# A change to a kernel

A Trainium2 kernel in raw Bass. Each change is traced through the code before it is run; then its result is given, and at the end why.

## The reference

~~~python
import numpy as np
import jax
import jax.numpy as jnp
def _softmax(x, axis=-1):
    return jax.nn.softmax(x, axis=axis)
def _gelu(x):
    return jax.nn.gelu(x, approximate=True)
def _silu(x):
    return jax.nn.silu(x)
def _sigmoid(x):
    return jax.nn.sigmoid(x)
def _layernorm(x, axis=-1, eps=1e-05):
    m = jnp.mean(x, axis=axis, keepdims=True)
    v = jnp.var(x, axis=axis, keepdims=True)
    return (x - m) / jnp.sqrt(v + eps)
def _scatter_add(tgt, idx, src, axis=0):
    return tgt.at[idx].add(src)
def _segment_sum(src, seg, n):
    return jax.ops.segment_sum(src, seg, n)
kernel_name = 'mk_gnn_resnorm_d1_gnn_r8_b0dc7f'
def setup_inputs(seed: int=0):
    np.random.seed(seed)
    _w = jnp.asarray
    def _rec_inputs():
        import jax
        import jax.numpy as jnp
        _gk = jax.random.key(seed)
        x = -0.000202 + 1 * jax.random.normal(jax.random.fold_in(_gk, 1), (12500, 64), jnp.float32)
        src = jax.random.randint(jax.random.fold_in(_gk, 2), (200000,), 0, 12500, jnp.int32)
        dst = jax.random.randint(jax.random.fold_in(_gk, 3), (200000,), 0, 12500, jnp.int32)
        _o = jnp.argsort(dst, stable=True)
        src = src[_o]
        dst = dst[_o]
        return (x, src, dst)
    x, src, dst = _rec_inputs()
    def _L0_gnn_setup():
        import jax, jax.numpy as jnp
        import numpy as np
        N_NODES = 12500
        N_EDGES = 150000
        HID = 64
        N_LAYERS = 3
        GAMMA = -0.45
        ZETA = 1.05
        key = jax.random.key(seed)
        ks = jax.random.split(key, 8)
        s = 0.05
        return {'features': jax.random.normal(ks[0], (N_NODES, HID), jnp.float32), 'nb_W': jax.random.normal(ks[1], (N_LAYERS, HID, HID), jnp.float32) * s, 'nb_b': jnp.zeros((N_LAYERS, HID), jnp.float32), 'self_W': jax.random.normal(ks[2], (N_LAYERS, HID, HID), jnp.float32) * s, 'self_b': jnp.zeros((N_LAYERS, HID), jnp.float32), 'att1_W': jax.random.normal(ks[3], (N_LAYERS, 2 * HID, HID), jnp.float32) * s, 'att1_b': jnp.zeros((N_LAYERS, HID), jnp.float32), 'att2_W': jax.random.normal(ks[4], (N_LAYERS, HID, 1), jnp.float32) * s, 'att2_b': jnp.zeros((N_LAYERS, 1), jnp.float32), 'row': jax.random.randint(ks[5], (N_EDGES,), 0, N_NODES, jnp.int32), 'col': jax.random.randint(ks[6], (N_EDGES,), 0, N_NODES, jnp.int32)}
    _L0_gnn_all = _L0_gnn_setup()
    _L0_gnn_in = {k: v for k, v in _L0_gnn_all.items() if k in ('nb_W', 'nb_b', 'self_W', 'self_b', 'att1_W', 'att1_b', 'att2_W', 'att2_b')}
    del _L0_gnn_all
    return {'x': x, 'src': src, 'dst': dst, 'L0_gnn_nb_W': _L0_gnn_in['nb_W'], 'L0_gnn_nb_b': _L0_gnn_in['nb_b'], 'L0_gnn_self_W': _L0_gnn_in['self_W'], 'L0_gnn_self_b': _L0_gnn_in['self_b'], 'L0_gnn_att1_W': _L0_gnn_in['att1_W'], 'L0_gnn_att1_b': _L0_gnn_in['att1_b'], 'L0_gnn_att2_W': _L0_gnn_in['att2_W'], 'L0_gnn_att2_b': _L0_gnn_in['att2_b']}
def reference(x, src, dst, L0_gnn_nb_W, L0_gnn_nb_b, L0_gnn_self_W, L0_gnn_self_b, L0_gnn_att1_W, L0_gnn_att1_b, L0_gnn_att2_W, L0_gnn_att2_b):
    import jax
    import jax.numpy as jnp
    def _L0_gnn_ref(features, nb_W, nb_b, self_W, self_b, att1_W, att1_b, att2_W, att2_b, row, col):
        import jax, jax.numpy as jnp
        import numpy as np
        N_NODES = 12500
        N_EDGES = 150000
        HID = 64
        N_LAYERS = 3
        GAMMA = -0.45
        ZETA = 1.05
        n = features.shape[0]
        x = features
        out = features
        for l in range(N_LAYERS):
            f1 = jax.nn.relu(x[row] @ nb_W[l] + nb_b[l])
            f2 = jax.nn.relu(x[col] @ self_W[l] + self_b[l])
            h = jax.nn.relu(jnp.concatenate([f1, f2], axis=1) @ att1_W[l] + att1_b[l])
            log_alpha = (h @ att2_W[l] + att2_b[l])[:, 0]
            mask = jnp.clip(jax.nn.sigmoid(log_alpha) * (ZETA - GAMMA) + GAMMA, 0.0, 1.0)
            rowsum = jax.ops.segment_sum(mask, row, num_segments=n) + 1e-06
            d_inv_sqrt = jnp.clip(rowsum ** (-0.5), 0.0, 10.0)
            vals = mask * d_inv_sqrt[row] * d_inv_sqrt[col]
            x = jax.ops.segment_sum(vals[:, None] * x[col], row, num_segments=n)
            out = out + x
        return out
    x = _layernorm(x + _L0_gnn_ref(x, L0_gnn_nb_W, L0_gnn_nb_b, L0_gnn_self_W, L0_gnn_self_b, L0_gnn_att1_W, L0_gnn_att1_b, L0_gnn_att2_W, L0_gnn_att2_b, src, dst), axis=-1)
    return x
_drawn_inputs = setup_inputs
def setup_inputs(seed=0):
    import zlib
    import numpy as np
    out = dict(_drawn_inputs(seed))
    spreads = {'L0_gnn_nb_b': (0.0, 0.8),
     'L0_gnn_self_b': (0.0, 0.8),
     'L0_gnn_att1_b': (0.0, 0.8),
     'L0_gnn_att2_b': (0.0, 0.8)}
    factors = {'L0_gnn_nb_W': 8.0, 'L0_gnn_self_W': 8.0, 'L0_gnn_att1_W': 8.0, 'L0_gnn_att2_W': 8.0}
    for name, (base, spread) in spreads.items():
        noise = np.random.default_rng([zlib.crc32(name.encode()), seed]).standard_normal(out[name].shape)
        drawn = base * np.exp(spread * noise) if base else spread * noise
        out[name] = jnp.asarray(drawn.astype(out[name].dtype))
    for name, factor in factors.items():
        out[name] = (out[name] * factor).astype(out[name].dtype)
    return out
~~~

## The kernel

This version passes the check below. Parts that the changes do not touch are left out, as marked.

~~~python
from contextlib import ExitStack
import concourse.bass as bass
from concourse import mybir
F32 = mybir.dt.float32
BF16 = mybir.dt.bfloat16
I32 = mybir.dt.int32
ALU = mybir.AluOpType
ACT = mybir.ActivationFunctionType
AX = mybir.AxisListType
ds = bass.ds
GAMMA, ZETA = -0.45, 1.05
PARTS = 128
def ceil_div(a, b):
    return -(-a // b)
class Steps:
    def __init__(self, sem, base=0):
        self.sem, self.base, self.n = sem, base, 0
    def mark(self, instruction):
        self.n += 1
        return instruction.then_inc(self.sem, 1)
    def wait(self, engine):
        engine.wait_ge(self.sem, self.base + self.n)
def build(nc, x, src, dst, nb_W, nb_b, self_W, self_b, att1_W, att1_b, att2_W, att2_b, out):
    NODES, HID = x.shape
    EDGES = src.shape[0]
    LAYERS = nb_W.shape[0]
    U = 8
    GRP = 4
    BLOCKS = ceil_div(NODES, PARTS)
    NODE_STEPS = ceil_div(BLOCKS, 2 * GRP)
    NB = NODE_STEPS * 2 * GRP
    FULL = NODES // PARTS
    LAST = NODES - FULL * PARTS
    EC = EDGES // PARTS
    EREST = EDGES - EC * PARTS
    SORT_STEPS = ceil_div(EC + (EREST > 0), 2 * U)
    ECP = SORT_STEPS * 2 * U
    EMPTY = ECP * PARTS - EDGES
    TILES = ceil_div(EDGES + BLOCKS * (PARTS - 1), 4 * U * PARTS) * 4 * U
    A_STEPS = TILES // (2 * U)
    B_STEPS = TILES // (4 * U)
    AHEAD = 4 * U
    SLOTS = max(TILES, ceil_div(EDGES + BLOCKS * (PARTS - 1) + EMPTY, PARTS))
    NONE = BLOCKS + 1
    TABLE = NB * PARTS
    ctx = ExitStack()
    with ctx:
        def sb(name, shape, dt):
            return ctx.enter_context(nc.sbuf_tensor(name, shape, dt))
        def sem(name):
            return ctx.enter_context(nc.semaphore(name))
        def two(name):
            return [sem(f"{name}{h}") for h in range(2)]
        slot_table = nc.dram_tensor("slot_table", (PARTS * SLOTS, 2), I32, kind="Internal").ap()
        qx_table = nc.dram_tensor("qx_table", (TABLE, 2 * HID), F32, kind="Internal").ap()
        y_table = nc.dram_tensor("y_table", (TABLE, HID), F32, kind="Internal").ap()
        kept_x = nc.dram_tensor("kept_x", (A_STEPS * PARTS, U * HID), F32, kind="Internal").ap()
        iota_i = sb("iota_i", [PARTS, PARTS], I32)
        iota_b = sb("iota_b", [PARTS, PARTS], BF16)
        iota_f = sb("iota_f", [PARTS, PARTS], F32)
# ... lines 61 to 63 left out
        after = sb("after", [PARTS, PARTS], BF16)
        before_f = sb("before_f", [PARTS, PARTS], F32)
        ident_b = sb("ident_b", [PARTS, PARTS], BF16)
        ident_f = sb("ident_f", [PARTS, PARTS], F32)
        zeros_b = sb("zeros_b", [PARTS, 512], BF16)
# ... lines 69 to 72 left out
        x_cur = sb("x_cur", [PARTS, NB, HID], F32)
        total = sb("total", [PARTS, NB, HID], F32)
        acc = sb("acc", [PARTS, NB, HID], F32)
        p3 = sb("p3", [PARTS, NB * 3 * HID], BF16)
        p3v = p3[:, :].rearrange("p (b s d) -> p b s d", s=3, d=HID)
# ... lines 78 to 80 left out
        stat = sb("stat", [PARTS, 4, NB], F32)
        row_lo = sb("row_lo", [PARTS, TILES + AHEAD], BF16)
        col_lo = sb("col_lo", [PARTS, TILES + AHEAD], BF16)
        col_hi = sb("col_hi", [PARTS, TILES + AHEAD], BF16)
        col_id = sb("col_id", [PARTS, TILES + AHEAD], I32)
        mask = sb("mask", [PARTS, TILES + AHEAD], F32)
        block_of = sb("block_of", [1, TILES], I32)
# ... lines 88 to 103 left out
        b2_all = sb("b2_all", [PARTS, LAYERS], F32)
        w_cur = sb("w_cur", [HID, 2 * HID], F32)
# ... lines 106 to 109 left out
        b2_cur = sb("b2_cur", [PARTS, 1], F32)
        def ring(name, shape, dt):
            return [sb(f"{name}{h}", shape, dt) for h in range(2)]
        onehot = ring("onehot", [PARTS, U, PARTS], BF16)
        onehot_t = ring("onehot_t", [PARTS, U, PARTS], BF16)
        index = ring("index", [PARTS, U], I32)
        pay = ring("pay", [PARTS, U, 2], I32)
        got = ring("got", [PARTS, U, 2 * HID], F32)
        hidden = ring("hidden", [PARTS, U, HID], F32)
        small = ring("small", [PARTS, 5, U], F32)
# ... lines 120 to 123 left out
        g_edge = ring("g_edge", [PARTS, 2, U], F32)
        g_weighted = sb("g_weighted", [PARTS, U, PARTS], F32)
        k_edge = ring("k_edge", [PARTS, 3, U], F32)
        k_weighted = sb("k_weighted", [PARTS, U, PARTS], F32)
        k_x = ring("k_x", [PARTS, U, HID], F32)
        k_d = sb("k_d", [PARTS, 2, U], F32)
        x_t = ring("x_t", [HID, GRP * PARTS], F32)
        f_t = [k_weighted[:, h * GRP:(h + 1) * GRP, :].rearrange("p g m -> p (g m)") for h in range(2)]
        qx = ring("qx", [PARTS, GRP, 2 * HID], F32)
        rest = [hidden[h][:, :, :].rearrange("p (w g) d -> p w g d", w=2) for h in range(2)]
        cnt = sb("cnt", [PARTS, 4], F32)
        cnt_i = sb("cnt_i", [PARTS, 2], I32)
        cnt_w = sb("cnt_w", [PARTS, PARTS], F32)
        bank = [ctx.enter_context(nc.psum_tensor(f"bank{i}", [PARTS, 512], F32)) for i in range(8)]
        bank_t = [bank[h][:, :].bitcast(BF16).rearrange("p (k m) -> p k m", k=U) for h in range(2)]
        bank_p = [bank[2 + h][:, :].rearrange("p (k d) -> p k d", k=U) for h in range(2)]
# ... lines 140 to 155 left out
        n_cur = sem("n_cur")
        n_x, n_xt, n_xtc, n_f, n_fc, n_pq, n_q, n_qst = (
            two("n_x"), two("n_xt"), two("n_xtc"), two("n_f"), two("n_fc"), two("n_pq"), two("n_q"), two("n_qst"))
        n_ch = sem("n_ch")
        a_idx, a_got, a_kept, a_onehot, a_tr, a_trc, a_p, a_add, a_sum, a_sig, a_m3, a_row = (
            two("a_idx"), two("a_got"), sem("a_kept"), two("a_onehot"), two("a_tr"), two("a_trc"), two("a_p"),
            two("a_add"), two("a_sum"), two("a_sig"), two("a_m3"), two("a_row"))
        a_ch = sem("a_ch")
        m_rows, m_ch, m_sqrt, m_d, m_y, m_yst = (
            sem("m_rows"), sem("m_ch"), sem("m_sqrt"), sem("m_d"), sem("m_y"), sem("m_yst"))
        g_idx, g_edges, g_got, g_w, g_o, g_acc = (
            two("g_idx"), two("g_edges"), two("g_got"), sem("g_w"), two("g_o"), sem("g_acc"))
        k_edges, k_xin, k_onehot, k_tr, k_trc, k_w, k_o, k_acc = (
            two("k_edges"), two("k_xin"), two("k_onehot"), two("k_tr"), two("k_trc"), sem("k_w"), two("k_o"),
            sem("k_acc"))
        k_rows = [two("k_rows_a"), two("k_rows_b")]
        k_sel = [two("k_sel_a"), two("k_sel_b")]
        b_ch, b_add = sem("b_ch"), sem("b_add")
        l_end = sem("l_end")
        f_ch, f_sqrt, f_out, f_done = sem("f_ch"), sem("f_sqrt"), sem("f_out"), sem("f_done")
        ROW_LOADS = 16 * (1 + (EREST > 0))
        loads = [0]
        GOT = 16 * U
# ... lines 179 to 181 left out
            def load(to, of):
                loads[0] += 16
                sp.dma_start(to, of).then_inc(s_load, 16)
# ... lines 185 to 289 left out
        def _(pe):
            mm = nc.tensor.matmul
            turn = nc.tensor.transpose
            def plus(to, lhsT, rhs):
                return mm(to, lhsT, rhs, start=False, stop=True, skip_group_check=True)
# ... lines 295 to 313 left out
            with pe.Fori(0, LAYERS) as l:
                pe.wait_ge(n_cur, l + 1)
                pe.sem_inc(pe_go, 1)
                with pe.Fori(0, NODE_STEPS) as b:
# ... lines 318 to 325 left out
                    for h in range(2):
                        pe.wait_ge(n_xtc[h], n + 1)
                        mm(bank[2 + h][:, :], w_cur[:, :], x_t[h][:, :], start=True, stop=True).then_inc(n_f[h], 1)
                    for h in range(2):
                        pe.wait_ge(n_fc[h], n + 1)
                        pe.wait_ge(n_q[h], n)
                        for i in range(GRP):
                            last = mm(bank[4 + h][:, i * PARTS:(i + 1) * PARTS], f_t[h][:, i * PARTS:(i + 1) * PARTS],
                                      a1_cur[:, :], start=True, stop=True)
                        last.then_inc(n_pq[h], 1)
                mm(bank_r[:, :], zeros_b[:, 0:PARTS], zeros_b[:, :], start=True, stop=True, skip_group_check=True)
                with pe.Fori(0, A_STEPS) as b:
                    g = l * A_STEPS + b
                    for h in range(2):
                        pe.load(blk, block_of[0:1, ds((b * 2 + h) * U, U)])
                        at = [pe.snap(r, min_val=0, max_val=BLOCKS - 1) for r in blk]
                        pe.wait_ge(a_onehot[h], g + 1)
                        for k in range(U):
                            last = turn(bank_t[h][:, k, :], onehot[h][:, k, :], ident_b[:, :])
                        last.then_inc(a_tr[h], 1)
                        pe.wait_ge(a_trc[h], g + 1)
                        pe.wait_ge(a_add[h], g)
                        for k in range(U):
                            for s in range(3):
                                last = mm(bank_p[h][:, k, :], onehot_t[h][:, k, :],
                                          p3v[:, ds(at[k], 1), s, :].rearrange("p o d -> p (o d)"),
                                          start=(s == 0), stop=(s == 2))
                        last.then_inc(a_p[h], 1)
# ... lines 354 to 358 left out
                def turn_columns(j, n):
                    pe.wait_ge(k_onehot[j], n)
                    for k in range(U):
                        last = turn(bank_t[j][:, k, :], onehot[j][:, k, :], ident_b[:, :])
                    last.then_inc(k_tr[j], 1)
                turn_columns(0, l * (B_STEPS + 1) + 1)
                with pe.Fori(0, B_STEPS) as b:
                    g = l * B_STEPS + b
                    for j in range(2):
# ... lines 368 to 377 left out
                        pe.wait_ge(k_w, g * 2 + (j + 1))
                        pe.wait_ge(k_xin[j], (g + 1) * 16)
                        for k in range(U):
                            last = mm(bank_p[0][:, k, :], k_weighted[:, k, :], k_x[j][:, k, :], start=True, stop=True)
                        last.then_inc(k_o[j], 1)
                        pe.wait_ge(g_w, g * 2 + (j + 1))
                        pe.wait_ge(g_got[j], (g + 1) * GOT)
                        for k in range(U):
                            last = mm(bank_p[1][:, k, :], g_weighted[:, k, :], got[j][:, k, 0:HID],
                                      start=True, stop=True)
                        last.then_inc(g_o[j], 1)
                pe.wait_ge(k_trc[0], (l + 1) * (B_STEPS + 1))
                pe.sem_inc(pe_go, 1)
        @block.scalar
        def _(act):
# ... lines 393 to 399 left out
            with act.Fori(0, LAYERS) as l:
                with act.Fori(0, NODE_STEPS) as b:
                    n = l * NODE_STEPS + b
                    for h in range(2):
                        act.wait_ge(n_xt[h], n + 1)
                        a.copy(x_t[h][:, :], bank[h][0:HID, :]).then_inc(n_xtc[h], 1)
                    for h in range(2):
# ... lines 407 to 409 left out
                for h in range(2):
                    act.wait_ge(g_idx[h], l * (B_STEPS + 1))
                    a.copy(index[h][:, :], col_id[:, h * U:(h + 1) * U]).then_inc(a_idx[h], 1)
                with act.Fori(0, A_STEPS) as b:
                    g = l * A_STEPS + b
                    for h in range(2):
                        act.wait_ge(a_tr[h], g + 1)
                        act.wait_ge(a_p[h], g)
                        a.copy(onehot_t[h][:, :, :], bank_t[h]).then_inc(a_trc[h], 1)
                        act.wait_ge(a_sum[h], g + 1)
                        a.activation(small[h][:, 1, :], small[h][:, 0, :], ACT.Sigmoid,
                                     bias=b2_cur[:, :]).then_inc(a_sig[h], 1)
                        act.wait_ge(a_got[h], (g + 1) * GOT)
                        a.copy(index[h][:, :], col_id[:, ds((b * 2 + 2 + h) * U, U)]).then_inc(a_idx[h], 1)
                act.wait_ge(m_ch, l * 8 + 2)
                a.activation(stat[:, 0, :], rows_sum[:, :], ACT.Sqrt).then_inc(m_sqrt, 1)
                def gather_edges(j, at):
                    a.copy(index[j][:, :], col_id[:, ds(at, U)]).then_inc(g_idx[j], 1)
                    a.copy(g_edge[j][:, 0, :], row_lo[:, ds(at, U)])
                    a.copy(g_edge[j][:, 1, :], mask[:, ds(at, U)]).then_inc(g_edges[j], 1)
                def look_edges(j, at):
                    a.copy(k_edge[j][:, 0, :], row_lo[:, ds(at, U)])
                    a.copy(k_edge[j][:, 1, :], mask[:, ds(at, U)])
                    a.copy(k_edge[j][:, 2, :], col_hi[:, ds(at, U)]).then_inc(k_edges[j], 1)
                def turned(j, n, g):
                    act.wait_ge(k_tr[j], n)
                    act.wait_ge(k_rows[j][1], g)
                    a.copy(onehot_t[j][:, :, :], bank_t[j]).then_inc(k_trc[j], 1)
# ... lines 438 to 444 left out
                with act.Fori(0, B_STEPS) as b:
                    g = l * B_STEPS + b
                    for j in range(2):
                        turned(1 - j, [g, l * (B_STEPS + 1) + b + 1][j] + 1, g + j)
                        act.wait_ge(k_w, g * 2 + (j + 1))
                        look_edges(j, (b * 4 + (2 * j + 5)) * U)
                        act.wait_ge(g_w, g * 2 + (j + 1))
                        act.wait_ge(g_got[j], (g + 1) * GOT)
                        gather_edges(j, (b * 4 + (2 * j + 4)) * U)
            act.wait_ge(f_ch, 5)
            a.activation(stat[:, 2, :], stat[:, 1, :], ACT.Sqrt, bias=eps[:, :], scale=1.0 / HID).then_inc(f_sqrt, 1)
        @block.vector
        def _(dve):
# ... lines 458 to 460 left out
            def link(instruction, steps=None):
                (steps or c).mark(instruction)
                (steps or c).wait(dve)
# ... lines 464 to 503 left out
            link(v.tensor_copy(cnt[:, 1:2], cnt_i[:, 1:2]))
            link(v.tensor_scalar(cnt[:, 2:3], cnt[:, 1:2], float(PARTS), None, ALU.mult))
            v.tensor_copy(cnt_w[:, :], cnt[:, 2:3].to_broadcast([PARTS, PARTS])).then_inc(s_tiles, 1)
            def build_onehot(to, of):
                wide = [PARTS, U, PARTS]
                return v.tensor_tensor(to[:, :, :], iota_b[:, :].unsqueeze(1).to_broadcast(wide),
                                       of.unsqueeze(2).to_broadcast(wide), ALU.is_equal)
# ... lines 511 to 540 left out
            link(v.tensor_scalar(total[:, :, :], total[:, :, :], 2.0, None, ALU.mult))
# ... lines 542 to 551 left out
            blk = [dve.alloc_register(f"dve_blk{k}") for k in range(U)]
            with dve.Fori(0, LAYERS) as l:
# ... lines 554 to 556 left out
                v.tensor_copy(b2_cur[:, :], b2_all[:, ds(l, 1)]).then_inc(n_cur, 1)
                dve.wait_ge(n_cur, l + 1)
                dve.sem_inc(dve_go, 1)
                with dve.Fori(0, NODE_STEPS) as b:
# ... lines 561 to 576 left out
                with dve.Fori(0, A_STEPS) as b:
                    g = l * A_STEPS + b
                    for h in range(2):
                        at = (b * 2 + h) * U
                        e = Steps(a_ch, (g * 2 + h) * 6)
                        sm, m3 = small[h], mask3[h]
                        dve.wait_ge(a_row[h], g)
                        build_onehot(onehot[h], row_lo[:, ds(at, U)]).then_inc(a_onehot[h], 1)
                        dve.wait_ge(a_p[h], g + 1)
                        dve.wait_ge(a_got[h], (g + 1) * GOT)
                        v.tensor_tensor(hidden[h][:, :, :], bank_p[h], got[h][:, :, 0:HID], ALU.add).then_inc(a_add[h], 1)
                        dve.wait_ge(a_add[h], g + 1)
# ... lines 589 to 591 left out
                        v.tensor_reduce(sm[:, 0, :], hidden[h][:, :, :], AX.X, ALU.add).then_inc(a_sum[h], 1)
                        dve.wait_ge(a_sig[h], g + 1)
                        link(v.tensor_scalar(sm[:, 2, :], sm[:, 1, :], ZETA - GAMMA, GAMMA, ALU.mult, ALU.add), e)
                        link(v.tensor_scalar(sm[:, 3, :], sm[:, 2, :], 0.0, 1.0, ALU.max, ALU.min), e)
# ... lines 596 to 615 left out
                def look_onehot(j, at, used):
                    dve.wait_ge(k_tr[j], used)
                    build_onehot(onehot[j], col_lo[:, ds(at, U)]).then_inc(k_onehot[j], 1)
# ... lines 619 to 621 left out
                with dve.Fori(0, B_STEPS) as b:
                    g = l * B_STEPS + b
                    for j in range(2):
                        w = Steps(b_ch, g * 2 + j)
                        look_onehot(1 - j, (b * 4 + (2 * j + 3)) * U, [g, l * (B_STEPS + 1) + b + 1][j])
                        dve.wait_ge(k_edges[j], l * (B_STEPS + 1) + b + 1)
                        for q in range(2):
                            dve.wait_ge(k_rows[j][q], g + 1)
                            for k in range(U // 2):
                                i = q * (U // 2) + k
                                last = v.scalar_tensor_tensor(
                                    out=k_weighted[:, i, 0:NB], in0=iota_b[:, 0:NB], scalar=k_edge[j][:, 2, i:i + 1],
                                    in1=bank_d[j][q][:, k, 0:NB], op0=ALU.is_equal, op1=ALU.mult,
                                    accum_out=k_d[:, 0, i:i + 1])
                            last.then_inc(k_sel[j][q], 1)
                        dve.wait_ge(k_sel[j][1], g + 1)
                        link(v.tensor_tensor(k_d[:, 1, :], k_d[:, 0, :], k_edge[j][:, 1, :], ALU.mult), w)
                        for k in range(U):
                            last = v.tensor_scalar(k_weighted[:, k, :], iota_f[:, :], k_edge[j][:, 0, k:k + 1],
                                                   k_d[:, 1, k:k + 1], ALU.is_equal, ALU.mult)
                        last.then_inc(k_w, 1)
                        dve.wait_ge(g_edges[j], l * (B_STEPS + 1) + b + 1)
                        for k in range(U):
                            last = v.tensor_scalar(g_weighted[:, k, :], iota_f[:, :], g_edge[j][:, 0, k:k + 1],
                                                   g_edge[j][:, 1, k:k + 1], ALU.is_equal, ALU.mult)
                        last.then_inc(g_w, 1)
                        for n, (summed, signal) in enumerate(((k_o[j], k_acc), (g_o[j], g_acc))):
                            dve.load(blk, block_of[0:1, ds((b * 4 + (2 * j + 1 - n)) * U, U)])
                            at = [dve.snap(r, min_val=0, max_val=BLOCKS - 1) for r in blk]
                            dve.wait_ge(summed, g + 1)
                            for k in range(U):
                                one = acc[:, ds(at[k], 1), :].rearrange("p o d -> p (o d)")
                                v.tensor_tensor(one, one, bank_p[n][:, k, :], ALU.add).then_inc(b_add, 1)
                                dve.wait_ge(b_add, (g * 2 + j) * (2 * U) + (n * U + k + 1))
                dve.wait_ge(k_tr[0], (l + 1) * (B_STEPS + 1))
                dve.wait_ge(m_yst, (l + 1) * 16)
                v.tensor_tensor(x_cur[:, :, :], acc[:, :, :], d_wide, ALU.mult).then_inc(l_end, 1)
                dve.wait_ge(l_end, l * 2 + 1)
                v.tensor_tensor(total[:, :, :], total[:, :, :], x_cur[:, :, :], ALU.add).then_inc(l_end, 1)
                dve.wait_ge(l_end, l * 2 + 2)
# ... lines 662 to 667 left out
            link(v.tensor_tensor(acc[:, :, :], total[:, :, :], total[:, :, :], ALU.mult), e)
            link(v.tensor_reduce(stat[:, 1, :], acc[:, :, :], AX.X, ALU.add), e)
# ... lines 670 to 673 left out
NAMES = {"x": "x", "src": "src", "dst": "dst", "L0_gnn_nb_W": "nb_W", "L0_gnn_nb_b": "nb_b",
         "L0_gnn_self_W": "self_W", "L0_gnn_self_b": "self_b", "L0_gnn_att1_W": "att1_W",
         "L0_gnn_att1_b": "att1_b", "L0_gnn_att2_W": "att2_W", "L0_gnn_att2_b": "att2_b"}
def kernel(**inputs):
# ... lines 678 to 682 left out
    for name, arg in NAMES.items():
        a = np.ascontiguousarray(inputs[name])
        arrays[f"in_{arg}"] = a
        args[arg] = nc.dram_tensor(f"in_{arg}", a.shape, mybir.dt.from_np(a.dtype), kind="ExternalInput").ap()
    shape = inputs["x"].shape
    args["out"] = nc.dram_tensor("out_0", shape, F32, kind="ExternalOutput").ap()
# ... lines 689 to 692 left out
~~~

## The check

Each version is built for the chip and then run in the instruction-level simulator with its race detector on. The run must end, and the outputs must be finite and agree with the reference within bounds. A version can fail by a data race, a semaphore race, a deadlock, NaN or inf, wrong values, a read of memory that it has not written, or a refusal by the build. The simulator fills memory that was never written with NaN and refuses most reads of bytes that still belong to an earlier tile.

## Change 1, to the kernel above

~~~diff
--- before.py
+++ after.py
@@ -36,11 +36,11 @@
     SORT_STEPS = ceil_div(EC + (EREST > 0), 2 * U)
     ECP = SORT_STEPS * 2 * U
     EMPTY = ECP * PARTS - EDGES
-    TILES = ceil_div(EDGES + BLOCKS * (PARTS - 1), 4 * U * PARTS) * 4 * U
+    TILES = ceil_div(EDGES + BLOCKS * PARTS, 4 * U * PARTS) * 4 * U
     A_STEPS = TILES // (2 * U)
     B_STEPS = TILES // (4 * U)
     AHEAD = 4 * U
-    SLOTS = max(TILES, ceil_div(EDGES + BLOCKS * (PARTS - 1) + EMPTY, PARTS))
+    SLOTS = max(TILES, ceil_div(EDGES + (BLOCKS + 1) * PARTS + EMPTY, PARTS))
     NONE = BLOCKS + 1
     TABLE = NB * PARTS
     ctx = ExitStack()
@@ -72,7 +72,7 @@
         eps = sb("eps", [PARTS, 1], F32)
         x_cur = sb("x_cur", [PARTS, NB, HID], F32)
         total = sb("total", [PARTS, NB, HID], F32)
-        acc = sb("acc", [PARTS, NB, HID], F32)
+        acc = sb("acc", [PARTS, NB + U, HID], F32)
         p3 = sb("p3", [PARTS, NB * 3 * HID], BF16)
         p3v = p3[:, :].rearrange("p (b s d) -> p b s d", s=3, d=HID)
         d_node = sb("d_node", [PARTS, NB], F32)
@@ -84,7 +84,8 @@
         col_hi = sb("col_hi", [PARTS, TILES + AHEAD], BF16)
         col_id = sb("col_id", [PARTS, TILES + AHEAD], I32)
         mask = sb("mask", [PARTS, TILES + AHEAD], F32)
-        block_of = sb("block_of", [1, TILES], I32)
+        block_of = sb("block_of", [1, TILES + AHEAD], mybir.dt.int16)
+        spot_of = sb("spot_of", [1, TILES], mybir.dt.int16)
         raw = p3[:, 0:4 * ECP].bitcast(I32).rearrange("p (w c) -> p w c", w=2)
         row_in = raw[:, 0, :]
         col_in = raw[:, 1, :]
@@ -116,19 +117,19 @@
         pay = ring("pay", [PARTS, U, 2], I32)
         got = ring("got", [PARTS, U, 2 * HID], F32)
         hidden = ring("hidden", [PARTS, U, HID], F32)
-        small = ring("small", [PARTS, 5, U], F32)
+        small = ring("small", [PARTS, 8, U], F32)
         small_i = ring("small_i", [PARTS, 3, U], I32)
         mask3 = ring("mask3", [PARTS, U, 3], BF16)
         rank_f = ring("rank_f", [PARTS, U], F32)
         junk = sb("junk", [PARTS, PARTS], F32)
-        g_edge = ring("g_edge", [PARTS, 2, U], F32)
-        g_weighted = sb("g_weighted", [PARTS, U, PARTS], F32)
-        k_edge = ring("k_edge", [PARTS, 3, U], F32)
-        k_weighted = sb("k_weighted", [PARTS, U, PARTS], F32)
+        g_mask = ring("g_mask", [PARTS, U], F32)
+        g_hot = sb("g_hot", [PARTS, U, PARTS], F32)
+        k_edge = ring("k_edge", [PARTS, 2, U], F32)
+        k_d = ring("k_d", [PARTS, 2, U], F32)
+        k_hot = sb("k_hot", [PARTS, U, PARTS], F32)
         k_x = ring("k_x", [PARTS, U, HID], F32)
-        k_d = sb("k_d", [PARTS, 2, U], F32)
-        x_t = ring("x_t", [HID, GRP * PARTS], F32)
-        f_t = [k_weighted[:, h * GRP:(h + 1) * GRP, :].rearrange("p g m -> p (g m)") for h in range(2)]
+        x_t = [g_hot[0:HID, h * GRP:(h + 1) * GRP, :].rearrange("p g m -> p (g m)") for h in range(2)]
+        f_t = [k_hot[:, h * GRP:(h + 1) * GRP, :].rearrange("p g m -> p (g m)") for h in range(2)]
         qx = ring("qx", [PARTS, GRP, 2 * HID], F32)
         rest = [hidden[h][:, :, :].rearrange("p (w g) d -> p w g d", w=2) for h in range(2)]
         cnt = sb("cnt", [PARTS, 4], F32)
@@ -161,6 +162,7 @@
             two("a_idx"), two("a_got"), sem("a_kept"), two("a_onehot"), two("a_tr"), two("a_trc"), two("a_p"),
             two("a_add"), two("a_sum"), two("a_sig"), two("a_m3"), two("a_row"))
         a_ch = sem("a_ch")
+        k_xs, g_xs, k_wd = sem("k_xs"), sem("g_xs"), sem("k_wd")
         m_rows, m_ch, m_sqrt, m_d, m_y, m_yst = (
             sem("m_rows"), sem("m_ch"), sem("m_sqrt"), sem("m_d"), sem("m_y"), sem("m_yst"))
         g_idx, g_edges, g_got, g_w, g_o, g_acc = (
@@ -170,7 +172,6 @@
             sem("k_acc"))
         k_rows = [two("k_rows_a"), two("k_rows_b")]
         k_sel = [two("k_sel_a"), two("k_sel_b")]
-        b_ch, b_add = sem("b_ch"), sem("b_add")
         l_end = sem("l_end")
         f_ch, f_sqrt, f_out, f_done = sem("f_ch"), sem("f_sqrt"), sem("f_out"), sem("f_done")
         ROW_LOADS = 16 * (1 + (EREST > 0))
@@ -325,7 +326,7 @@
                         last.then_inc(n_xt[h], 1)
                     for h in range(2):
                         pe.wait_ge(n_xtc[h], n + 1)
-                        mm(bank[2 + h][:, :], w_cur[:, :], x_t[h][:, :], start=True, stop=True).then_inc(n_f[h], 1)
+                        mm(bank[2 + h][:, :], w_cur[:, :], x_t[h], start=True, stop=True).then_inc(n_f[h], 1)
                     for h in range(2):
                         pe.wait_ge(n_fc[h], n + 1)
                         pe.wait_ge(n_q[h], n)
@@ -334,23 +335,28 @@
                                       a1_cur[:, :], start=True, stop=True)
                         last.then_inc(n_pq[h], 1)
                 mm(bank_r[:, :], zeros_b[:, 0:PARTS], zeros_b[:, :], start=True, stop=True, skip_group_check=True)
+                def spread(h, at, used, read):
+                    pe.load(blk, block_of[0:1, ds(at, U)])
+                    ids = [pe.snap(r, min_val=0, max_val=BLOCKS - 1) for r in blk]
+                    pe.wait_ge(a_onehot[h], used + 1)
+                    for k in range(U):
+                        last = turn(bank_t[h][:, k, :], onehot[h][:, k, :], ident_b[:, :])
+                    last.then_inc(a_tr[h], 1)
+                    pe.wait_ge(a_trc[h], used + 1)
+                    pe.wait_ge(a_add[h], read)
+                    for k in range(U):
+                        for s in range(3):
+                            last = mm(bank_p[h][:, k, :], onehot_t[h][:, k, :],
+                                      p3v[:, ds(ids[k], 1), s, :].rearrange("p o d -> p (o d)"),
+                                      start=(s == 0), stop=(s == 2))
+                    last.then_inc(a_p[h], 1)
+                spread(0, 0, l * (A_STEPS + 1), l * A_STEPS)
                 with pe.Fori(0, A_STEPS) as b:
                     g = l * A_STEPS + b
                     for h in range(2):
+                        spread(1 - h, (b * 2 + (h + 1)) * U, [g, l * (A_STEPS + 1) + b + 1][h], g + h)
                         pe.load(blk, block_of[0:1, ds((b * 2 + h) * U, U)])
                         at = [pe.snap(r, min_val=0, max_val=BLOCKS - 1) for r in blk]
-                        pe.wait_ge(a_onehot[h], g + 1)
-                        for k in range(U):
-                            last = turn(bank_t[h][:, k, :], onehot[h][:, k, :], ident_b[:, :])
-                        last.then_inc(a_tr[h], 1)
-                        pe.wait_ge(a_trc[h], g + 1)
-                        pe.wait_ge(a_add[h], g)
-                        for k in range(U):
-                            for s in range(3):
-                                last = mm(bank_p[h][:, k, :], onehot_t[h][:, k, :],
-                                          p3v[:, ds(at[k], 1), s, :].rearrange("p o d -> p (o d)"),
-                                          start=(s == 0), stop=(s == 2))
-                        last.then_inc(a_p[h], 1)
                         pe.wait_ge(a_m3[h], g + 1)
                         for k in range(U):
                             last = plus(bank_r[:, ds(at[k] * 4, 3)], onehot[h][:, k, :], mask3[h][:, k, :])
@@ -375,17 +381,20 @@
                                               d3[:, s, :], start=(s == 0), stop=(s == 2))
                             last.then_inc(k_rows[j][q], 1)
                         turn_columns(1 - j, [g, l * (B_STEPS + 1) + b + 1][j] + 1)
-                        pe.wait_ge(k_w, g * 2 + (j + 1))
-                        pe.wait_ge(k_xin[j], (g + 1) * 16)
-                        for k in range(U):
-                            last = mm(bank_p[0][:, k, :], k_weighted[:, k, :], k_x[j][:, k, :], start=True, stop=True)
-                        last.then_inc(k_o[j], 1)
-                        pe.wait_ge(g_w, g * 2 + (j + 1))
-                        pe.wait_ge(g_got[j], (g + 1) * GOT)
-                        for k in range(U):
-                            last = mm(bank_p[1][:, k, :], g_weighted[:, k, :], got[j][:, k, 0:HID],
-                                      start=True, stop=True)
-                        last.then_inc(g_o[j], 1)
+                        n = g * 2 + (j + 1)
+                        for bank_o, hot, rows, hot_ready, rows_ready, read, done, at in (
+                                (bank[2], k_hot, k_x[j], k_w, k_xs, k_acc, k_o[j], (b * 4 + (2 * j + 1)) * U),
+                                (bank[3], g_hot, got[j], g_w, g_xs, g_acc, g_o[j], (b * 4 + 2 * j) * U)):
+                            pe.load(blk, spot_of[0:1, ds(at, U)])
+                            spot = [pe.snap(r, min_val=0, max_val=(U - 1) * HID) for r in blk]
+                            pe.wait_ge(read, n - 1)
+                            mm(bank_o[:, :], zeros_b[:, 0:PARTS], zeros_b[:, :], start=True, stop=True,
+                               skip_group_check=True)
+                            pe.wait_ge(hot_ready, n)
+                            pe.wait_ge(rows_ready, n)
+                            for k in range(U):
+                                last = plus(bank_o[:, ds(spot[k], HID)], hot[:, k, :], rows[:, k, 0:HID])
+                            last.then_inc(done, 1)
                 pe.wait_ge(k_trc[0], (l + 1) * (B_STEPS + 1))
                 pe.sem_inc(pe_go, 1)
         @block.scalar
@@ -402,7 +411,7 @@
                     n = l * NODE_STEPS + b
                     for h in range(2):
                         act.wait_ge(n_xt[h], n + 1)
-                        a.copy(x_t[h][:, :], bank[h][0:HID, :]).then_inc(n_xtc[h], 1)
+                        a.copy(x_t[h], bank[h][0:HID, :]).then_inc(n_xtc[h], 1)
                     for h in range(2):
                         act.wait_ge(n_f[h], n + 1)
                         act.wait_ge(n_pq[h], n)
@@ -410,27 +419,27 @@
                 for h in range(2):
                     act.wait_ge(g_idx[h], l * (B_STEPS + 1))
                     a.copy(index[h][:, :], col_id[:, h * U:(h + 1) * U]).then_inc(a_idx[h], 1)
+                def spread_turned(h, used):
+                    act.wait_ge(a_tr[h], used + 1)
+                    act.wait_ge(a_p[h], used)
+                    a.copy(onehot_t[h][:, :, :], bank_t[h]).then_inc(a_trc[h], 1)
+                spread_turned(0, l * (A_STEPS + 1))
                 with act.Fori(0, A_STEPS) as b:
                     g = l * A_STEPS + b
                     for h in range(2):
-                        act.wait_ge(a_tr[h], g + 1)
-                        act.wait_ge(a_p[h], g)
-                        a.copy(onehot_t[h][:, :, :], bank_t[h]).then_inc(a_trc[h], 1)
+                        spread_turned(1 - h, [g, l * (A_STEPS + 1) + b + 1][h])
                         act.wait_ge(a_sum[h], g + 1)
-                        a.activation(small[h][:, 1, :], small[h][:, 0, :], ACT.Sigmoid,
-                                     bias=b2_cur[:, :]).then_inc(a_sig[h], 1)
+                        a.activation(small[h][:, 1, :], small[h][:, 7, :], ACT.Exp, scale=-1.0).then_inc(a_sig[h], 1)
                         act.wait_ge(a_got[h], (g + 1) * GOT)
                         a.copy(index[h][:, :], col_id[:, ds((b * 2 + 2 + h) * U, U)]).then_inc(a_idx[h], 1)
                 act.wait_ge(m_ch, l * 8 + 2)
                 a.activation(stat[:, 0, :], rows_sum[:, :], ACT.Sqrt).then_inc(m_sqrt, 1)
                 def gather_edges(j, at):
                     a.copy(index[j][:, :], col_id[:, ds(at, U)]).then_inc(g_idx[j], 1)
-                    a.copy(g_edge[j][:, 0, :], row_lo[:, ds(at, U)])
-                    a.copy(g_edge[j][:, 1, :], mask[:, ds(at, U)]).then_inc(g_edges[j], 1)
+                    a.copy(g_mask[j][:, :], mask[:, ds(at, U)]).then_inc(g_edges[j], 1)
                 def look_edges(j, at):
-                    a.copy(k_edge[j][:, 0, :], row_lo[:, ds(at, U)])
-                    a.copy(k_edge[j][:, 1, :], mask[:, ds(at, U)])
-                    a.copy(k_edge[j][:, 2, :], col_hi[:, ds(at, U)]).then_inc(k_edges[j], 1)
+                    a.copy(k_edge[j][:, 0, :], mask[:, ds(at, U)])
+                    a.copy(k_edge[j][:, 1, :], col_hi[:, ds(at, U)]).then_inc(k_edges[j], 1)
                 def turned(j, n, g):
                     act.wait_ge(k_tr[j], n)
                     act.wait_ge(k_rows[j][1], g)
@@ -446,10 +455,19 @@
                     g = l * B_STEPS + b
                     for j in range(2):
                         turned(1 - j, [g, l * (B_STEPS + 1) + b + 1][j] + 1, g + j)
-                        act.wait_ge(k_w, g * 2 + (j + 1))
+                        act.wait_ge(k_xin[j], (g + 1) * 16)
+                        act.wait_ge(k_wd, g * 2 + (j + 1))
+                        for k in range(U):
+                            last = a.activation(k_x[j][:, k, :], k_x[j][:, k, :], ACT.Copy, scale=k_d[j][:, 1, k:k + 1])
+                        last.then_inc(k_xs, 1)
                         look_edges(j, (b * 4 + (2 * j + 5)) * U)
-                        act.wait_ge(g_w, g * 2 + (j + 1))
                         act.wait_ge(g_got[j], (g + 1) * GOT)
+                        act.wait_ge(g_edges[j], l * (B_STEPS + 1) + b + 1)
+                        for k in range(U):
+                            last = a.activation(got[j][:, k, 0:HID], got[j][:, k, 0:HID], ACT.Copy,
+                                                scale=g_mask[j][:, k:k + 1])
+                        last.then_inc(g_xs, 1)
+                        act.wait_ge(g_xs, g * 2 + (j + 1))
                         gather_edges(j, (b * 4 + (2 * j + 4)) * U)
             act.wait_ge(f_ch, 5)
             a.activation(stat[:, 2, :], stat[:, 1, :], ACT.Sqrt, bias=eps[:, :], scale=1.0 / HID).then_inc(f_sqrt, 1)
@@ -501,7 +519,7 @@
             dve.wait_ge(s_hist, 1)
             link(v.tensor_scalar(cnt_i[:, 0:1], bank[5][:, 0:1], float(PARTS - 1), None, ALU.add))
             link(v.tensor_scalar(cnt_i[:, 1:2], cnt_i[:, 0:1], shift, None, ALU.logical_shift_right))
-            link(v.tensor_copy(cnt[:, 1:2], cnt_i[:, 1:2]))
+            link(v.tensor_scalar(cnt[:, 1:2], cnt_i[:, 1:2], 1.0, None, ALU.max))
             link(v.tensor_scalar(cnt[:, 2:3], cnt[:, 1:2], float(PARTS), None, ALU.mult))
             v.tensor_copy(cnt_w[:, :], cnt[:, 2:3].to_broadcast([PARTS, PARTS])).then_inc(s_tiles, 1)
             def build_onehot(to, of):
@@ -538,6 +556,12 @@
                 last.then_inc(s_blk, 1)
                 dve.wait_ge(s_blkuse, n + 1)
                 link(v.tensor_copy(block_of[0:1, at:at + w], bank[5][0:1, 0:w]))
+            v.memset(block_of[0:1, TILES:TILES + AHEAD], BLOCKS - 1)
+            steps_wide = [1, TILES // U, U]
+            by_step = block_of[0:1, 0:TILES].rearrange("p (t k) -> p t k", k=U)
+            spots = spot_of[0:1, :].rearrange("p (t k) -> p t k", k=U)
+            link(v.tensor_tensor(spots, by_step, by_step[:, :, 0:1].to_broadcast(steps_wide), ALU.subtract))
+            link(v.tensor_scalar(spot_of[0:1, :], spot_of[0:1, :], float(HID), None, ALU.mult))
             link(v.tensor_scalar(total[:, :, :], total[:, :, :], 2.0, None, ALU.mult))
             dve.wait_ge(s_back, 16)
             slot_col = slots_in[:, 0:TILES, 1]
@@ -549,7 +573,7 @@
             link(v.tensor_copy(col_lo[:, 0:TILES], col_tmp))
             v.tensor_scalar(x_cur[:, :, :], total[:, :, :], 0.5, None, ALU.mult).then_inc(s_edges, 1)
             dve.wait_ge(s_edges, 1)
-            blk = [dve.alloc_register(f"dve_blk{k}") for k in range(U)]
+            blk = dve.alloc_register("dve_blk")
             with dve.Fori(0, LAYERS) as l:
                 for cur, every in ((w_cur, w_all), (a1_cur, a1_all), (b1_cur, b1_all), (a2_cur, a2_all)):
                     v.tensor_copy(cur[:, :], every[:, ds(l, 1), :].rearrange("p o d -> p (o d)"))
@@ -574,24 +598,31 @@
                                              ALU.subtract), e)
                         link(v.tensor_copy(part[:, :, 1, :], rest[h][:, 1]), e)
                         e.mark(v.tensor_tensor(part[:, :, 2, :], rest[h][:, 1], part[:, :, 1, :], ALU.subtract))
+                def spread_onehot(h, at, freed):
+                    dve.wait_ge(a_row[h], freed)
+                    build_onehot(onehot[h], row_lo[:, ds(at, U)]).then_inc(a_onehot[h], 1)
+                spread_onehot(0, 0, l * A_STEPS)
                 with dve.Fori(0, A_STEPS) as b:
                     g = l * A_STEPS + b
                     for h in range(2):
                         at = (b * 2 + h) * U
-                        e = Steps(a_ch, (g * 2 + h) * 6)
+                        e = Steps(a_ch, (g * 2 + h) * 9)
                         sm, m3 = small[h], mask3[h]
-                        dve.wait_ge(a_row[h], g)
-                        build_onehot(onehot[h], row_lo[:, ds(at, U)]).then_inc(a_onehot[h], 1)
-                        dve.wait_ge(a_p[h], g + 1)
+                        spread_onehot(1 - h, (b * 2 + (h + 1)) * U, g + h)
+                        dve.wait_ge(a_p[h], [l * (A_STEPS + 1) + b, g][h] + 1)
                         dve.wait_ge(a_got[h], (g + 1) * GOT)
                         v.tensor_tensor(hidden[h][:, :, :], bank_p[h], got[h][:, :, 0:HID], ALU.add).then_inc(a_add[h], 1)
                         dve.wait_ge(a_add[h], g + 1)
                         link(v.scalar_tensor_tensor(out=hidden[h][:, :, :], in0=hidden[h][:, :, :], scalar=0.0,
                                                     in1=a2_cur[:, :].unsqueeze(1).to_broadcast([PARTS, U, HID]),
                                                     op0=ALU.max, op1=ALU.mult), e)
-                        v.tensor_reduce(sm[:, 0, :], hidden[h][:, :, :], AX.X, ALU.add).then_inc(a_sum[h], 1)
+                        link(v.tensor_reduce(sm[:, 0, :], hidden[h][:, :, :], AX.X, ALU.add), e)
+                        v.tensor_scalar(sm[:, 7, :], sm[:, 0, :], b2_cur[:, :], -80.0, ALU.add,
+                                        ALU.max).then_inc(a_sum[h], 1)
                         dve.wait_ge(a_sig[h], g + 1)
-                        link(v.tensor_scalar(sm[:, 2, :], sm[:, 1, :], ZETA - GAMMA, GAMMA, ALU.mult, ALU.add), e)
+                        link(v.tensor_scalar(sm[:, 5, :], sm[:, 1, :], 1.0, None, ALU.add), e)
+                        link(v.reciprocal(sm[:, 6, :], sm[:, 5, :]), e)
+                        link(v.tensor_scalar(sm[:, 2, :], sm[:, 6, :], ZETA - GAMMA, GAMMA, ALU.mult, ALU.add), e)
                         link(v.tensor_scalar(sm[:, 3, :], sm[:, 2, :], 0.0, 1.0, ALU.max, ALU.min), e)
                         v.tensor_copy(mask[:, ds(at, U)], sm[:, 3, :])
                         link(v.tensor_copy(m3[:, :, 0], sm[:, 3, :]), e)
@@ -622,7 +653,7 @@
                 with dve.Fori(0, B_STEPS) as b:
                     g = l * B_STEPS + b
                     for j in range(2):
-                        w = Steps(b_ch, g * 2 + j)
+                        n = g * 2 + (j + 1)
                         look_onehot(1 - j, (b * 4 + (2 * j + 3)) * U, [g, l * (B_STEPS + 1) + b + 1][j])
                         dve.wait_ge(k_edges[j], l * (B_STEPS + 1) + b + 1)
                         for q in range(2):
@@ -630,32 +661,26 @@
                             for k in range(U // 2):
                                 i = q * (U // 2) + k
                                 last = v.scalar_tensor_tensor(
-                                    out=k_weighted[:, i, 0:NB], in0=iota_b[:, 0:NB], scalar=k_edge[j][:, 2, i:i + 1],
+                                    out=k_hot[:, i, 0:NB], in0=iota_b[:, 0:NB], scalar=k_edge[j][:, 1, i:i + 1],
                                     in1=bank_d[j][q][:, k, 0:NB], op0=ALU.is_equal, op1=ALU.mult,
-                                    accum_out=k_d[:, 0, i:i + 1])
+                                    accum_out=k_d[j][:, 0, i:i + 1])
                             last.then_inc(k_sel[j][q], 1)
                         dve.wait_ge(k_sel[j][1], g + 1)
-                        link(v.tensor_tensor(k_d[:, 1, :], k_d[:, 0, :], k_edge[j][:, 1, :], ALU.mult), w)
-                        for k in range(U):
-                            last = v.tensor_scalar(k_weighted[:, k, :], iota_f[:, :], k_edge[j][:, 0, k:k + 1],
-                                                   k_d[:, 1, k:k + 1], ALU.is_equal, ALU.mult)
-                        last.then_inc(k_w, 1)
-                        dve.wait_ge(g_edges[j], l * (B_STEPS + 1) + b + 1)
-                        for k in range(U):
-                            last = v.tensor_scalar(g_weighted[:, k, :], iota_f[:, :], g_edge[j][:, 0, k:k + 1],
-                                                   g_edge[j][:, 1, k:k + 1], ALU.is_equal, ALU.mult)
-                        last.then_inc(g_w, 1)
-                        for n, (summed, signal) in enumerate(((k_o[j], k_acc), (g_o[j], g_acc))):
-                            dve.load(blk, block_of[0:1, ds((b * 4 + (2 * j + 1 - n)) * U, U)])
-                            at = [dve.snap(r, min_val=0, max_val=BLOCKS - 1) for r in blk]
+                        v.tensor_tensor(k_d[j][:, 1, :], k_d[j][:, 0, :], k_edge[j][:, 0, :], ALU.mult).then_inc(k_wd, 1)
+                        build_onehot(k_hot, row_lo[:, ds((b * 4 + (2 * j + 1)) * U, U)]).then_inc(k_w, 1)
+                        build_onehot(g_hot, row_lo[:, ds((b * 4 + 2 * j) * U, U)]).then_inc(g_w, 1)
+                        for i, (summed, read, other, added) in enumerate((
+                                (k_o[j], k_acc, g_acc, n - 1), (g_o[j], g_acc, k_acc, n))):
+                            dve.load(blk, block_of[0:1, ds((b * 4 + (2 * j + 1 - i)) * U, 1)])
+                            first = dve.snap(blk, min_val=0, max_val=BLOCKS - 1)
                             dve.wait_ge(summed, g + 1)
-                            for k in range(U):
-                                one = acc[:, ds(at[k], 1), :].rearrange("p o d -> p (o d)")
-                                v.tensor_tensor(one, one, bank_p[n][:, k, :], ALU.add).then_inc(b_add, 1)
-                                dve.wait_ge(b_add, (g * 2 + j) * (2 * U) + (n * U + k + 1))
+                            dve.wait_ge(other, added)
+                            some = acc[:, ds(first, U), :].rearrange("p b d -> p (b d)")
+                            v.tensor_tensor(some, some, bank[2 + i][:, :], ALU.add).then_inc(read, 1)
+                dve.wait_ge(g_acc, (l + 1) * (2 * B_STEPS))
                 dve.wait_ge(k_tr[0], (l + 1) * (B_STEPS + 1))
                 dve.wait_ge(m_yst, (l + 1) * 16)
-                v.tensor_tensor(x_cur[:, :, :], acc[:, :, :], d_wide, ALU.mult).then_inc(l_end, 1)
+                v.tensor_tensor(x_cur[:, :, :], acc[:, 0:NB, :], d_wide, ALU.mult).then_inc(l_end, 1)
                 dve.wait_ge(l_end, l * 2 + 1)
                 v.tensor_tensor(total[:, :, :], total[:, :, :], x_cur[:, :, :], ALU.add).then_inc(l_end, 1)
                 dve.wait_ge(l_end, l * 2 + 2)
@@ -665,8 +690,8 @@
             link(v.tensor_scalar(stat[:, 3, :], stat[:, 0, :], 1.0 / HID, None, ALU.mult), e)
             link(v.tensor_tensor(total[:, :, :], total[:, :, :], stat[:, 3, :].unsqueeze(2).to_broadcast(wide),
                                  ALU.subtract), e)
-            link(v.tensor_tensor(acc[:, :, :], total[:, :, :], total[:, :, :], ALU.mult), e)
-            link(v.tensor_reduce(stat[:, 1, :], acc[:, :, :], AX.X, ALU.add), e)
+            link(v.tensor_tensor(acc[:, 0:NB, :], total[:, :, :], total[:, :, :], ALU.mult), e)
+            link(v.tensor_reduce(stat[:, 1, :], acc[:, 0:NB, :], AX.X, ALU.add), e)
             dve.wait_ge(f_sqrt, 1)
             link(v.reciprocal(stat[:, 0, :], stat[:, 2, :]), e)
             v.tensor_tensor(total[:, :, :], total[:, :, :], stat[:, 0, :].unsqueeze(2).to_broadcast(wide),
~~~

### Trace

1. Hunks in order.
- TILES and SLOTS formulas.
- `acc` gains U blocks. `block_of` becomes int16 with AHEAD more columns. `spot_of` is new.
- `small` grows to 8 rows. `g_edge` becomes `g_mask`, and the `*_weighted` tensors become `*_hot`. `k_edge` has 2 rows. `k_d` becomes a ring. `x_t` becomes a view of `g_hot`.
- Semaphores `k_xs`, `g_xs`, `k_wd` are added; `b_ch`, `b_add` are removed.
- PE: phase A's spread runs one half ahead. Phase B zeroes banks 2 and 3 and accumulates at `spot`.
- ACT: turned copies run one ahead, Sigmoid becomes Exp, and `k_x` and `got` are scaled in place.
- - DVE: `cnt` floored at 1, spots built, `a_ch` base 9, one wide add per bank and half into `acc`.

2. Sizes. NODES 12500 gives BLOCKS 98 and NB 104. EDGES 200000 gives ECP 1568 and EMPTY 704. TILES is ceil(212544/4096)*32 = 52*32 = 1664, as before, so A_STEPS is 104 and B_STEPS 52. SLOTS becomes 213376/128 = 1667, from 1666. With the floor, an empty block takes 128 slots and a filled one at most e+127, so all real edges end inside 200000+98*128 = 212544 ≤ 1664*128 = 212992. Block 98 adds one phantom tile before NONE = 99, which is the `BLOCKS + 1` in SLOTS. Padding stays inside.

3. SBUF. `acc` +2048, `block_of` plus `spot_of` 3392+3328 against 6656 (+64), `small` +192, `g_edge` -64, `k_edge` -64, `k_d` +64, `x_t` -4096. The printed tensors shrink by 1856 bytes per partition.

4. Can a spot exceed 448? `by_step` subtracts the first block of each 8 tiles. Since `cnt` is at least 1 for every block, consecutive tiles differ by at most 1, so the greatest offset is 7, times 64 is 448, and 448+64 = 512 columns, one bank. The tail value of `block_of` is computed in lines left out; before the change the tail already lay past block 97's start and had to satisfy `max_val=BLOCKS - 1`. On `acc`, `ds(first, U)` reaches 97+8 = 105 of 112.

5. First write of new bytes. `block_of[TILES:TILES+AHEAD]` gets the memset to 97. `spot_of` is written by two linked DVE ops before PE can pass `pe.wait_ge(n_cur, l + 1)`. `row_lo` ahead was already read by the old `gather_edges`. The int16 values 97 and 448 are exact. A register load from int16 is new; the Trainium skill does not say that it is refused.

6. Phase A counts, trip 0, l=0. The early spread asks a_onehot[0] ≥ 1, given by `spread_onehot(0, 0, ...)`, and a_add[0] ≥ 0. At h=0 `spread(1, .., g=0, 0)` wants a_onehot[1] ≥ 1; DVE builds it first in the trip. DVE then waits a_p[0] ≥ 1. At h=1 DVE waits a_row[0] ≥ 1 before rewriting onehot[0]; PE's `plus` for h=0 needs a_m3[0] ≥ 1, already issued. PE spread(0) uses used=1, read=1: a_onehot[0] ≥ 2, a_add[0] ≥ 1. Trip b=50: a_p[0] ≥ 51 and a_p[1] ≥ 51. Last trip: a_onehot[0] and a_p[0] reach 105, which is l*(A_STEPS+1) for layer 1, while a_add[0] and a_row[0] reach 104 = l*A_STEPS. No cycle appears, and ACT's `spread_turned` uses the same sequence.

7. Does the surplus spread(0) race with phase B? It precedes the last `plus` of h=1 on PE, reading onehot[0], onehot_t[0] and p3. Matmuls complete in program order (the Trainium skill, TensorE page), and PE waits a_trc[0] inside the spread. Row sums come from that last `plus`, and ACT's first `turned(0, ..)` waits a later k_tr[0]. The exact row-sum wait is left out, but its matmul lies behind the surplus one.

8. `a_ch` base. Links per half were stt, two tensor_scalar, the m3 copy and two in lines left out: 6. Added are the linked reduce, the +1 and the reciprocal: 9. The base agrees.

9. Exp branch. sm[7] = max(sum+b2, -80), so exp is at most about 5.5e34, finite; +1 and reciprocal give the sigmoid. `small` row 7 exists. ACT no longer reads `b2_cur`; DVE does, after its own wait on n_cur.

10. `x_t` over `g_hot`. ACT writes it after n_xt, a PE transpose later than every g_o matmul. DVE rewrites `g_hot` only in phase B, long after n_f. `f_t` keeps its old arrangement under the name `k_hot`.

11. Phase B, banks. Removing `b_add` removes DVE's per-add completion waits. PE now waits `read` ≥ n-1 before zeroing: n=1 wants 0, n=52 wants 51, the layer's last wants 103. DVE increments k_acc and g_acc once each per half. At entry, bank 2 and bank 3 were last read by the a_add ops, complete before a_m3. `zeros_b` with start=True sets the bank to zero and sets its written bits, so each `plus` accumulates, including several tiles at one spot. DVE reads after k_o or g_o. The k read and a g matmul touch different banks.

12. Phase B, `acc`. The k add waits g_acc ≥ n-1, the g add waits k_acc ≥ n, so overlapping windows are serial. `dve.wait_ge(g_acc, (l + 1) * (2 * B_STEPS))` closes the final read; 104 increments per layer match.

13. In-place scaling. `k_x[j]` waits k_xin and k_wd ≥ n; PE waits k_xs ≥ n before reading. A reload behind k_o[j] would include that. `got[j]` waits g_got, and PE waits g_xs. `g_mask` is written by ACT; its wait is l*(B_STEPS+1)+b+1 against one early plus b copies. `act.wait_ge(g_xs, ...)` stands before `gather_edges` rewrites it. `k_d[j][:, 1]` is rewritten two halves later, behind k_o, hence behind k_xs. `k_edge[j]` is rewritten after k_wd, incremented by its last reader.

14. `k_hot` is selection scratch, then the one-hot. k_sel[j][1] orders the overwrite, and the previous k_o was awaited before the next half. `g_hot` is likewise behind g_o. PE's k_o needs k_xs, which needs k_wd, issued before DVE waits k_o: no cycle.

15. Legality. Copy with a `[P, 1]` scale is an ordinary activation operand; DVE takes one PSUM input in the wide add. PE holds more snapped registers than before (32 in each of the phase A and phase B loop bodies); DVE's old body snapped 32 as well. That leaves some build risk.

16. Weighing. No fault was found. The riskiest new access is the wide read-modify-write of `acc[:, ds(first, U), :]` from a bank filled at runtime spots; the floor at 1 bounds it and `dve.wait_ge(other, added)` orders it. The forecast is a pass, with int16 register loads and the register count as residual doubts.

Verdict before the run: it passes the check (chance of passing: 79 in 100).

### Result

The version passed the check.

## Why change 1 passed

A near version produced NaN or inf:

~~~text
NonfiniteError: dt.float32@small1_set:[[56, 128], [1, 8]]_acted has 2 nonfinite elements, 0.1953125%
~~~

From that version to this one:

~~~diff
--- before.py
+++ after.py
@@ -109,5 +109,5 @@
         b1_cur = sb("b1_cur", [PARTS, HID], F32)
         a2_cur = sb("a2_cur", [PARTS, HID], F32)
-        minus_b2 = sb("minus_b2", [PARTS, 1], F32)
+        b2_cur = sb("b2_cur", [PARTS, 1], F32)
         def ring(name, shape, dt):
             return [sb(f"{name}{h}", shape, dt) for h in range(2)]
@@ -118,5 +118,5 @@
         got = ring("got", [PARTS, U, 2 * HID], F32)
         hidden = ring("hidden", [PARTS, U, HID], F32)
-        small = ring("small", [PARTS, 7, U], F32)
+        small = ring("small", [PARTS, 8, U], F32)
         small_i = ring("small_i", [PARTS, 3, U], I32)
         mask3 = ring("mask3", [PARTS, U, 3], BF16)
@@ -430,6 +430,5 @@
                         spread_turned(1 - h, [g, l * (A_STEPS + 1) + b + 1][h])
                         act.wait_ge(a_sum[h], g + 1)
-                        a.activation(small[h][:, 1, :], small[h][:, 0, :], ACT.Exp, scale=-1.0,
-                                     bias=minus_b2[:, :]).then_inc(a_sig[h], 1)
+                        a.activation(small[h][:, 1, :], small[h][:, 7, :], ACT.Exp, scale=-1.0).then_inc(a_sig[h], 1)
                         act.wait_ge(a_got[h], (g + 1) * GOT)
                         a.copy(index[h][:, :], col_id[:, ds((b * 2 + 2 + h) * U, U)]).then_inc(a_idx[h], 1)
@@ -580,5 +579,5 @@
                     v.tensor_copy(cur[:, :], every[:, ds(l, 1), :].rearrange("p o d -> p (o d)"))
                 v.tensor_copy(bias_cur[:, :], bias_all[:, ds(l, 1)])
-                v.tensor_scalar(minus_b2[:, :], b2_all[:, ds(l, 1)], -1.0, None, ALU.mult).then_inc(n_cur, 1)
+                v.tensor_copy(b2_cur[:, :], b2_all[:, ds(l, 1)]).then_inc(n_cur, 1)
                 dve.wait_ge(n_cur, l + 1)
                 dve.sem_inc(dve_go, 1)
@@ -608,5 +607,5 @@
                     for h in range(2):
                         at = (b * 2 + h) * U
-                        e = Steps(a_ch, (g * 2 + h) * 8)
+                        e = Steps(a_ch, (g * 2 + h) * 9)
                         sm, m3 = small[h], mask3[h]
                         spread_onehot(1 - h, (b * 2 + (h + 1)) * U, g + h)
@@ -618,5 +617,7 @@
                                                     in1=a2_cur[:, :].unsqueeze(1).to_broadcast([PARTS, U, HID]),
                                                     op0=ALU.max, op1=ALU.mult), e)
-                        v.tensor_reduce(sm[:, 0, :], hidden[h][:, :, :], AX.X, ALU.add).then_inc(a_sum[h], 1)
+                        link(v.tensor_reduce(sm[:, 0, :], hidden[h][:, :, :], AX.X, ALU.add), e)
+                        v.tensor_scalar(sm[:, 7, :], sm[:, 0, :], b2_cur[:, :], -80.0, ALU.add,
+                                        ALU.max).then_inc(a_sum[h], 1)
                         dve.wait_ge(a_sig[h], g + 1)
                         link(v.tensor_scalar(sm[:, 5, :], sm[:, 1, :], 1.0, None, ALU.add), e)
~~~

The change replaces `ACT.Sigmoid` by `ACT.Exp` of the negated logit, plus one, then a reciprocal. That intermediate is unbounded where a sigmoid is not: fp32 holds exp only up to an argument of about 88.7. The line that keeps it finite is `v.tensor_scalar(sm[:, 7, :], sm[:, 0, :], b2_cur[:, :], -80.0, ALU.add, ALU.max)`. With `scale=-1.0` the exponent is then at most 80, and exp(80) is about 5.5e34.

The near version applied Exp to the unclamped sum, with `bias=minus_b2[:, :]`. Its message names the `small1` output of the activation, with 2 of 128 × 8 = 1024 elements nonfinite, 0.1953125%. Two logits were therefore very likely below about -88.7. The message gives no inputs.

The floor loses nothing. For any logit below it the sigmoid is far under 0.3, so `ZETA - GAMMA, GAMMA` followed by the clip gives a mask of 0 either way. The added reduce link is matched by `a_ch` base 9 in place of 8.

The deciding rules are fp32's range, which is arithmetic, and the check's refusal of nonfinite intermediates, which is in the message. On a chip, inf + 1 and a reciprocal would likely also end in mask 0; not run.

The trace in hindsight. Step 9 decided it: "sm[7] = max(sum+b2, -80), so exp is at most about 5.5e34, finite". The weighing named the `acc` window as the riskiest access, whereas the near run failed in the Exp; step 9 had already closed that place. Step 8 rested on two links in lines left out; the near version's base of 8 with one link fewer agrees. Step 4's tail of `block_of`, step 7's row-sum wait and step 13's reload of `k_x` also rested on lines left out. The pass settles, for the build and simulator, the int16 register loads and the register count doubted in steps 5 and 15.

To carry over. When a sigmoid is rewritten as exp, add one and reciprocal, bound the exponent's argument before the exp and check that the bound cannot alter the clipped result.
